# A change to a kernel

A Trainium2 kernel in raw Bass. Each change is traced through the code before it is run; then its result is given, and at the end why.

## The inputs

From the reference program:

~~~python
kernel_name = 'mk_decoder_postln_d2_seqx_r8_e9dd71'
~~~

The reference program's inputs, by name, type and shape:

~~~text
x: float32 [4, 256, 256]
ctx_1024: float32 [4, 256, 128]
fside_BxSx2_0: float32 [4, 256, 2]
L0_attn_Wq: float32 [256, 1024]
L0_attn_Wk: float32 [256, 1024]
L0_attn_Wv: float32 [256, 2048]
L0_attn_Wg: float32 [256, 2048]
L0_attn_Ws: float32 [256, 1024]
L0_attn_Wo: float32 [2048, 256]
L0_attn_g_norm_weight: float32 [128]
L0_xattn_in_proj_w: float32 [256, 128]
L0_xattn_conv_w: float32 [256, 4]
L0_xattn_conv_b: float32 [256]
L0_xattn_x_proj_w: float32 [40, 256]
L0_xattn_dt_proj_w: float32 [256, 8]
L0_xattn_dt_proj_b: float32 [256]
L0_xattn_A_log: float32 [256, 16]
L0_xattn_D: float32 [256]
L0_ffn_w_router: float32 [64, 256]
L0_ffn_wg: float32 [64, 256, 176]
L0_ffn_wv: float32 [64, 256, 176]
L0_ffn_wo: float32 [64, 176, 256]
L0_ffn_swg: float32 [256, 176]
L0_ffn_swv: float32 [256, 176]
L0_ffn_swo: float32 [176, 256]
L1_attn_wq: float32 [256, 256]
L1_attn_bq: float32 [256]
L1_attn_wk: float32 [256, 256]
L1_attn_bk: float32 [256]
L1_attn_wv: float32 [256, 256]
L1_attn_bv: float32 [256]
L1_attn_wo: float32 [256, 256]
L1_attn_bo: float32 [256]
L1_xattn_Wq: float32 [256, 256]
L1_xattn_Wkv: float32 [128, 512]
L1_xattn_Wout: float32 [256, 256]
L1_xattn_bout: float32 [256]
L1_ffn_c_fc: float32 [256, 1024]
L1_ffn_c_proj: float32 [256, 1024]
~~~

## The kernel

This version passes the check below. Parts that the changes do not touch are left out, as marked.

~~~python
from contextlib import ExitStack
import numpy as np
import concourse.bass as bass
from concourse import mybir
F32 = mybir.dt.float32
BF16 = mybir.dt.bfloat16
ALU = mybir.AluOpType
ACT = mybir.ActivationFunctionType
AX = mybir.AxisListType
P = 128
B, T, D = 4, 256, 256
TOK = B * T
TILES = TOK // P
KD = D // P
LN_EPS = 1e-5
H, DK, DV, M = 16, 64, 128, 64
PAIRS = H // 2
CLAMP = 32.0
CTX = 128
DI, DS, DR, DC = 256, 16, 8, 4
ET = DI // P
XD = DR + 2 * DS
E, TOPK, F = 64, 6, 176
FH = F // 2
SC = E + 2
NJ = 4
NBLK = -(-((TOK * TOPK + E * (P - 1)) // P) // NJ) * NJ
LEAST_GROUPS = TOK * TOPK // P // NJ
ROUND = 1.5 * 2.0 ** 23
LH = 16
LB = P // (D // LH)
KVW = P + LB
XH, XD_H = 32, 8
XPAIRS = XH // 2
SLOT = 64
Q_PARTS, K_PARTS = (0, 0, 1, 0, 1, 2), (0, 1, 0, 2, 1, 0)
SHIFT = 6 * XD_H
GH = P // (2 * XD_H)
GAP = P // 2 - XD_H
VW = 3 * GAP + 2 * XD_H
XGROUPS = XH // GH
GP = GH // 2
ITEMS = B * GP
HF = 4 * D
KH = HF // P
TURN = dict(x1=0, x2=1, att0=2, x3=3, x4=4)
def at(i, per, c):
    return i * per + c
def build(nc, a, out):
    with ExitStack() as ctx:
        mem = [ctx]
        def sb(name, shape, dt=F32):
            return mem[-1].enter_context(nc.sbuf_tensor(name, shape, dt))
        def sem(name):
            return ctx.enter_context(nc.semaphore(name))
        ps = ctx.enter_context(nc.psum_tensor("ps", [P, 8, 512], F32))
        PJ, AB, X, Y = 0, 2, 4, 6
# ... lines 58 to 230 left out
        x_dram = nc.dram_tensor("x_dram", (TOK, D), F32).ap()
        y_dram = nc.dram_tensor("y_dram", (NBLK * P, D), F32).ap()
        x_dbl_dram = nc.dram_tensor("x_dbl_dram", (XD, TOK), F32).ap()
        x_loaded = sem("x_loaded")
        const_loaded = sem("const_loaded")
        const_set = sem("const_set")
        qks_loaded = sem("qks_loaded")
# ... lines 238 to 369 left out
        def bank(n, a=0, b=512):
            return ps[:, n, a:b]
        def pair(n):
            return ps[:, n:n + 2, :].rearrange("p a b -> p (a b)")
        def used_groups(engine):
            engine.wait_ge(groups_known, 1)
            return engine.value_load(groups[0:1, 0:1], min_val=LEAST_GROUPS, max_val=NBLK // NJ)
        def last_used_group(engine):
            engine.wait_ge(groups_known, 1)
            return engine.value_load(groups[0:1, 1:2], min_val=LEAST_GROUPS - 1, max_val=NBLK // NJ - 1)
        @block.sync
        def _(sp):
# ... lines 382 to 388 left out
            for dst, src in ((ident, "ident"), (tri, "tri"), (gn_half, "gnorm")):
                sp.dma_start(dst[:], a[src]).then_inc(const_loaded, 16)
            sp.dma_start(w_vg[:], a["wvg"][0]).then_inc(vg_loaded, 16)
            sp.dma_start(w_o[:], a["wo"][0]).then_inc(wo_loaded, 16)
# ... lines 393 to 405 left out
            def scan_rows(i, j):
                row = DR + 2 * i + j
                for dst, r in ((b_row, row), (c_row, row + DS)):
                    src = x_dbl_dram[bass.ds(r, 1), :].to_broadcast([P, TOK])
                    sp.dma_start(dst[:, j, :], src).then_inc(bc_loaded[j], 16)
            for j in range(2):
                scan_rows(0, j)
            def loads(i, last):
                sp.wait_ge(proj_ready, at(i, 14, 14))
                sp.dma_start(w_vg[:], a["wvg"][bass.ds(i + 1, 1)].rearrange("a p k n -> (a p) k n")).then_inc(vg_loaded, 16)
                if not last:
                    sp.wait_ge(proj_ready, at(i, 14, 20))
                    sp.dma_start(w_qks[:], a["wqks"][bass.ds(i + 2, 1)].rearrange("a p k n -> (a p) k n")).then_inc(qks_loaded, 16)
                sp.wait_ge(mixed_ready, at(i, 4, 4))
                sp.dma_start(w_o[:], a["wo"][bass.ds(i + 1, 1)].rearrange("a p k n -> (a p) k n")).then_inc(wo_loaded, 16)
                for j in range(2):
                    sp.wait_ge(read_out, at(i, 4, 2 * j + 2))
                    scan_rows(i + 1, j)
# ... lines 424 to 439 left out
            def store_y(i, j):
                sp.wait_ge(down_copied, at(i, NJ, j + 1) + TILES)
                rows = y_dram[bass.ds((i * NJ + j) * P, P), :]
                sp.dma_start(rows, y_out[:, j, :]).then_inc(y_stored[j], 16)
            def expert_of(i, j):
                return sp.value_load(expert_row[0:1, bass.ds(i * NJ + j, 1)], min_val=0, max_val=E - 1)
            def load_up(e, j):
                sp.dma_start(w_gv[:, j], a["w_gv"][bass.ds(e, 1)].rearrange("a p k n -> (a p) k n")).then_inc(w_loaded[j], 16)
            def load_down(e, j):
                sp.dma_start(w_dn[:, j], a["w_dn"][bass.ds(e, 1)].rearrange("a p k n -> (a p) k n")).then_inc(dn_loaded[j], 16)
            for j in range(NJ):
                e = expert_of(0, j)
                load_up(e, j)
                load_down(e, j)
            used = used_groups(sp)
            with sp.Fori(1, used) as i:
                for j in range(NJ):
                    sp.wait_ge(gv_ready, at(i, NJ, j + 1) + TILES - NJ)
                    load_up(expert_of(i, j), j)
                for j in range(NJ):
                    store_y(i - 1, j)
                    load_down(expert_of(i, j), j)
            for j in range(NJ):
                store_y(used - 1, j)
            sp.wait_ge(normed, 24)
            for dst, src in ((l_wq, "l_wq"), (l_wkv, "l_wkv"), (l_wo, "l_wo"), (l_bq, "l_bq"), (head_mask, "head_mask")):
                sp.dma_start(dst[:], a[src]).then_inc(layer_loaded, 16)
            sp.dma_start(l_bkv[:], a["l_bkv"].to_broadcast([P, 2 * D])).then_inc(layer_loaded, 16)
            sp.dma_start(l_bo[:], a["l_bo"].to_broadcast([P, D])).then_inc(layer_loaded, 16)
            sp.wait_ge(normed, 32)
            for dst, src in ((f_in, "f_in"), (f_out, "f_out")):
                sp.dma_start(dst[:], a[src]).then_inc(layer_loaded, 16)
            sp.wait_ge(normed, 48)
            sp.dma_start(out.rearrange("b (t p) d -> p (b t) d", p=P), xres[:]).then_inc(x_stored, 16)
            sp.wait_ge(x_stored, 32)
        @block.tensor
        def _(pe):
            mm = nc.tensor.matmul
            def project_qks(i, first):
                pe.wait_ge(qks_loaded, at(i, 16, 16))
                for n in range(6):
                    part, half = n // 2, n % 2
                    if n < 2:
                        if not first:
                            pe.wait_ge(gate_ready, at(i - 1, 8, 7 + n))
                    elif n < 4:
                        pe.wait_ge(qk_copied, at(i, 4, n - 1))
                    else:
                        pe.wait_ge(qk_copied, at(i, 4, n - 1))
                    for k in range(KD):
                        last = mm(bank(PJ + n % 2), w_qks[:, k, part * P:(part + 1) * P],
                                  xT[:, k, half * 512:(half + 1) * 512], start=(k == 0), stop=(k == KD - 1))
                    last.then_inc(proj_ready, 1)
            def step(i, last_pair):
                pe.wait_ge(qk_copied, at(i, 4, 4))
                for n in range(8):
                    b, h = n // 2, n % 2
                    if n >= 2:
                        pe.wait_ge(scores_masked, at(i, 8, n - 1))
                    r = slice(64 * h, 64 * h + 64)
                    c = b * T
                    mm(ps[:, AB + n % 2, 0:256], kT[r, c:c + P], qT[r, c:c + 256], start=True, stop=True)
                    mm(ps[:, AB + n % 2, 256:384], kT[r, c + P:c + 256], qT[r, c + P:c + 256],
                       start=True, stop=True).then_inc(scores_ready, 1)
                pe.wait_ge(eT_ready, at(i, 2, 2))
                pe.wait_ge(const_loaded, 48)
                pe.wait_ge(mixed_added, at(i, 4, 1))
                for n in range(2):
                    for t in range(4):
                        c = (4 * n + t) * P
                        last = nc.tensor.transpose(ps[:, X + n, t * P:(t + 1) * P], eT[:, c:c + P], ident[:])
                    last.then_inc(e_turned, 1)
                pe.wait_ge(lnz_ready, at(i, 1, 1))
                for n in range(2):
                    for t in range(4):
                        c = (4 * n + t) * P
                        last = nc.tensor.transpose(ps[:, Y + n, t * P:(t + 1) * P], zT[:, c:c + P], ident[:])
                    last.then_inc(z_turned, 1)
                pe.wait_ge(vg_loaded, at(i, 16, 16))
                def project_vg(t):
                    if t < 2:
                        pe.wait_ge(s_clipped, at(i, 2, t + 1))
                    else:
                        pe.wait_ge(gate_ready, at(i, 8, t - 1))
                    for k in range(KD):
                        last = mm(bank(PJ + t % 2), xT[:, k, t * P:(t + 1) * P], w_vg[:, k, :],
                                  start=(k == 0), stop=(k == KD - 1))
                    last.then_inc(proj_ready, 1)
                project_vg(0)
                project_vg(1)
                pe.wait_ge(e_copied, at(i, 2, 2))
                pe.wait_ge(scores_masked, at(i, 8, 8))
                for b in range(B):
                    for h in range(2):
                        n = 2 * b + h
                        m = slice(M * h, M * h + M)
                        o0 = ps[:, X + b // 2, (b % 2) * 256 + M * h:(b % 2) * 256 + M * h + M]
                        o1 = ps[:, X + b // 2, (b % 2) * 256 + P + M * h:(b % 2) * 256 + P + M * h + M]
                        mm(o0, aT[:, n, 0:P], e_tok[:, 2 * b, m], start=True, stop=True)
                        mm(o1, aT[:, n, P:256], e_tok[:, 2 * b, m], start=True, stop=False)
                        last = mm(o1, aT[:, n, 256:384], e_tok[:, 2 * b + 1, m], start=False, stop=True)
                last.then_inc(slots_ready, 1)
                for t in range(2, TILES):
                    project_vg(t)
                pe.wait_ge(w_ready, at(i, 1, 1))
                pe.wait_ge(zi_ready, at(i, 2, 2))
                for n in range(2):
                    for t in range(4):
                        r = 4 * n + t
# ... lines 549 to 551 left out
                def read(n):
                    b, h = n // 2, n % 2
                    if n % 4 == 0:
                        pe.wait_ge(wT_copied, at(i, 2, n // 4 + 1))
                    if n >= 2:
                        pe.wait_ge(read_masked, at(i, 8, n - 1))
                    r = slice(64 * h, 64 * h + 64)
                    c = b * T
                    mm(ps[:, AB + n % 2, 0:256], eT[r, c:c + P], wT[r, c:c + 256], start=True, stop=True)
                    mm(ps[:, AB + n % 2, 256:384], eT[r, c + P:c + 256], wT[r, c + P:c + 256],
                       start=True, stop=True).then_inc(read_ready, 1)
                def mix(n):
                    b, h = n // 2, n % 2
                    pe.wait_ge(read_masked, at(i, 8, n + 1))
                    vh = slice(DV * h, DV * h + DV)
                    o0 = ps[:, X + b, DV * h:DV * h + DV]
                    o1 = ps[:, X + b, 256 + DV * h:256 + DV * h + DV]
                    mm(o0, aT[:, n, 0:P], v[:, 2 * b, vh], start=True, stop=True)
                    mm(o1, aT[:, n, P:256], v[:, 2 * b, vh], start=True, stop=False)
                    last = mm(o1, aT[:, n, 256:384], v[:, 2 * b + 1, vh], start=False, stop=True)
                    if h == 1:
                        last.then_inc(o_ready, 1)
                read(0)
                for n in range(8):
                    if n < 7:
                        read(n + 1)
                    mix(n)
                if not last_pair:
                    project_qks(i + 1, False)
                pe.wait_ge(wo_loaded, at(i, 16, 16))
                def turn(b):
                    pe.wait_ge(o_gated, at(i, 4, b + 1))
                    if b >= 2:
                        pe.wait_ge(oT_copied, at(i, 4, b - 1))
                    for h in range(2):
                        for t in range(2):
                            last = nc.tensor.transpose(ps[:, AB + b % 2, (2 * h + t) * P:(2 * h + t + 1) * P],
                                                       on[:, 2 * (2 * b + t) + h, :], ident[:])
                    last.then_inc(o_turned, 1)
                def project_out(b):
                    pe.wait_ge(oT_copied, at(i, 4, b + 1))
                    if b >= 2:
                        pe.wait_ge(mixed_added, at(i, 4, b))
                    for t in range(2):
                        for h in range(2):
                            c = (2 * b + t) * P
                            last = mm(ps[:, X + b % 2, 256 * t:256 * t + 256], oT[:, h, c:c + P], w_o[:, h, :],
                                      start=(h == 0), stop=(h == 1))
                    last.then_inc(mixed_ready, 1)
                turn(0)
                for b in range(B):
                    if b < 3:
                        turn(b + 1)
                    project_out(b)
            pe.wait_ge(scan_consts, 48)
            for e in range(ET):
                for half in range(2):
                    mm(bank(X + 2 * e + half), w_in[:, e * P:(e + 1) * P], ctxT[:, half * 512:(half + 1) * 512],
                       start=True, stop=True).then_inc(scan_mm, 1)
            pe.wait_ge(x_loaded, 16)
            project_qks(0, True)
            pe.wait_ge(scan_consts, 96)
            pe.wait_ge(u_ready, 2)
            for half in range(2):
                for e in range(ET):
                    last = mm(ps[0:XD, X + half, :], xp_w[:, e, :], u[:, e, half * 512:(half + 1) * 512],
                              start=(e == 0), stop=(e == ET - 1))
                last.then_inc(scan_mm, 1)
            pe.wait_ge(x_dbl_copied, 2)
            for e in range(ET):
                for half in range(2):
                    mm(bank(X + 2 * e + half), dt_w[:, e * P:(e + 1) * P], x_dbl[0:DR, half * 512:(half + 1) * 512],
                       start=True, stop=True).then_inc(scan_mm, 1)
            pe.wait_ge(scan_act, 10)
            with pe.Fori(0, PAIRS - 1) as i:
                step(i, False)
            step(PAIRS - 1, True)
            def turn_x(n):
                for b in range(B):
                    pe.wait_ge(normed, 8 * n + 2 * b + 2)
                    for k in range(KD):
                        for t in range(2):
                            last = nc.tensor.transpose(ps[:, b, k * 256 + t * P:k * 256 + (t + 1) * P],
                                                       xres[:, 2 * b + t, k * P:(k + 1) * P], ident[:])
                    last.then_inc(x_turned, 1)
            for b in range(B):
                pe.wait_ge(y_gated, b + 1)
                for t in range(2):
                    for e in range(ET):
                        last = nc.tensor.transpose(ps[:, X + b, t * 256 + e * P:t * 256 + (e + 1) * P],
                                                   v[:, 2 * b + e, t * P:(t + 1) * P], ident[:])
                last.then_inc(y_turned, 1)
            turn_x(1)
            pe.wait_ge(moe_consts, 64)
            for t in range(TILES):
                if t % 2 == 0:
                    pe.wait_ge(xT_copied, t // 2 + 1)
                if t == 0:
                    pe.wait_ge(y_residual, 1)
                for k in range(KD):
                    last = mm(ps[:, X, t * E:(t + 1) * E], xT[:, k, t * P:(t + 1) * P], w_router[:, k, :],
                              start=(k == 0), stop=(k == KD - 1))
            last.then_inc(route_mm, 1)
            pe.wait_ge(route_vec, 2)
            pe.wait_ge(pool_set, 3)
            for t in range(TILES):
                for q in range(t + 1):
                    last = mm(ps[:, X + 1, t * E:(t + 1) * E], ones_bf[:] if q < t else tri_bf[:], chosen_bf[:, q, :],
                              start=(q == 0), stop=(q == t))
            for t in range(TILES):
                last = mm(ps[:, Y, 0:E], ones_bf[:], chosen_bf[:, t, :], start=(t == 0), stop=(t == TILES - 1))
            last.then_inc(route_mm, 1)
            pe.wait_ge(route_vec, 3)
            nc.tensor.transpose(ps[0:1, Y, 0:P], blk_expert[:], ident[:]).then_inc(route_mm, 1)
            for n in range(TILES * TOPK):
                pe.wait_ge(hot_ready, 2 * n + 2)
                mm(ps[:, Y + 1, 0:NBLK], row_hot[:, n % 4, :], blk_hot[:, n % 4, :], start=(n == 0),
                   stop=(n == TILES * TOPK - 1)).then_inc(hot_used, 1)
            def gate_up(n, j, x_of, w):
                for k in range(KD):
                    last = mm(ps[:, 2 * j + 1, 0:2 * F], x_of(k), w[:, k, :], start=(k == 0), stop=(k == KD - 1))
                last.then_inc(gv_ready, 1)
            def turn_hid(n, j):
                pe.wait_ge(hid_ready, n + 1)
                for f in range(2):
                    last = nc.tensor.transpose(ps[0:FH, 2 * j + 1, f * P:(f + 1) * P], hid[:, j, f * FH:(f + 1) * FH], ident[:])
                last.then_inc(hid_turned, 1)
            def down(n, j, w):
                pe.wait_ge(hidT_copied, n + 1)
                for f in range(2):
                    last = mm(ps[:, 2 * j + 1, 256:512], hidT[:, j, f * P:(f + 1) * P], w[:, f, :], start=(f == 0),
                              stop=(f == 1))
                last.then_inc(down_ready, 1)
# ... lines 685 to 696 left out
            def turn_g(i, j):
                pe.wait_ge(gathered[j], at(i, 16, 16))
                for k in range(KD):
                    last = nc.tensor.transpose(ps[:, 2 * j, k * P:(k + 1) * P], xg[:, j, k * P:(k + 1) * P], ident[:])
                last.then_inc(xg_turned, 1)
            def group(i, last_group):
                def up_g(j):
                    pe.wait_ge(xgT_copied, at(i, NJ, j + 1))
                    pe.wait_ge(w_loaded[j], at(i, 16, 16))
                    pe.wait_ge(down_copied, at(i, NJ, j + 1) + TILES - NJ)
                    gate_up(i * NJ + (j + TILES), j, lambda k: xgT[:, j, k * P:(k + 1) * P], w_gv[:, j])
                def down_g(j):
                    pe.wait_ge(dn_loaded[j], at(i, 16, 16))
                    down(i * NJ + (j + TILES), j, w_dn[:, j])
                    if not last_group:
                        turn_g(i + 1, j)
                for j in range(NJ):
# ... lines 714 to 726 left out
            def copy_x_wait(n):
                pe.wait_ge(xT_copied, 4 * TURN[f"x{n}"] + 4)
# ... lines 729 to 773 left out
            def turn_att(src):
                for b in range(B):
                    pe.wait_ge(kv_masked, B * KD + 2 * b + 2)
                    for k in range(KD):
                        for t in range(2):
                            last = nc.tensor.transpose(ps[:, 4 + b, k * 256 + t * P:k * 256 + (t + 1) * P],
                                                       src[:, 2 * b + t, k * P:(k + 1) * P], ident[:])
                    last.then_inc(x_turned, 1)
            def project_att(n, w):
                for t in range(TILES):
                    if n == 0:
                        pe.wait_ge(xT_copied, 4 * TURN["att0"] + t // 2 + 1)
                    if t >= 4:
                        pe.wait_ge(attended, 8 * n + t - 3)
                    for k in range(KD):
                        last = mm(ps[:, t % 4, 0:D], xT[:, k, t * P:(t + 1) * P], w[:, k, :], start=(k == 0),
                                  stop=(k == KD - 1))
                    last.then_inc(proj_out_ready, 1)
# ... lines 792 to 806 left out
            def turn_heads(n, m):
                for bank_n, src, copied in ((0, q_st, qsT_copied), (1, k_st, ksT_copied)):
                    pe.wait_ge(copied, at(m, 1, 1))
                    for t in range(TILES):
                        last = nc.tensor.transpose(bank(bank_n).bitcast(BF16)[:, t * P:(t + 1) * P],
                                                   src[:, t, bass.ds(n * 2, 2), :].rearrange("p a b -> p (a b)"),
                                                   ident_bf[:])
                    last.then_inc(heads_turned, 1)
            def rows(n, j, batches):
                pe.wait_ge(qsT_copied, at(n, 1, 2))
                pe.wait_ge(ksT_copied, at(n, 1, 2))
                for b in batches:
                    pe.wait_ge(rows_maxed, at(n, 4, b + 1))
                    for h in range(2):
                        r = slice(SLOT * h, SLOT * h + SLOT)
                        for q in range(2):
                            c = b * T + q * P
                            last = mm(ps[:, 4 + 2 * (b % 2) + h, q * 256:(q + 1) * 256], qsT[r, j, c:c + P],
                                      ksT[r, j, b * T:(b + 1) * T], start=True, stop=True)
                    last.then_inc(rows_ready, 1)
# ... lines 827 to 853 left out
            def attend(g, last_group):
                for it in range(ITEMS):
                    if it < ITEMS - 1:
                        columns(g, it + 1)
                    elif not last_group:
                        columns(g + 1, 0)
                    if last_group and it == GP:
                        pe.wait_ge(ternary, 2)
                        mm(ps[:, 0, 0:2], ones[:, 0:P], f_sum[:], start=True, stop=True).then_inc(f_total, 1)
                    values(g, it)
                    if it // GP == B - 1 and not last_group:
                        turn_heads((g + 1) * GP + it % GP, (g + 1) * GP + it % GP + XPAIRS)
            turn_heads(0, 0)
# ... lines 867 to 886 left out
            def up(t):
                if t % 2 == 0:
                    pe.wait_ge(part_cast, 9 + 2 * B + t // 2 + 1)
                if t >= 2:
                    pe.wait_ge(h_relu, 2 * t - 3)
                for n in range(2):
                    for j in range(3):
                        for k in range(KD):
                            last = mm(bank(2 * (t % 2) + n), x_part[:, j, k, t * P:(t + 1) * P],
                                      q_in[:, k, n * 512:(n + 1) * 512], start=(j == 0 and k == 0),
                                      stop=(j == 2 and k == KD - 1))
                last.then_inc(h_ready, 1)
            def turn_h(t):
                pe.wait_ge(hq_ready, t + 1)
                if t >= 2:
                    pe.wait_ge(hqT_copied, t - 1)
                for k in range(KH):
                    last = nc.tensor.transpose(ps[:, 4 + t % 2, :].bitcast(BF16)[:, k * P:(k + 1) * P],
                                               hid_q[:, t % 2, k * P:(k + 1) * P], ident_bf[:])
                last.then_inc(hq_turned, 1)
            def down_f(t):
                pe.wait_ge(hqT_copied, t + 1)
                if t >= 2:
                    pe.wait_ge(f_added, t - 1)
                for k in range(KH):
                    last = mm(ps[:, 6 + t % 2, 0:D], hid_q[:, 2 + t % 2, k * P:(k + 1) * P], q_out[:, k, :],
                              start=(k == 0), stop=(k == KH - 1))
                last.then_inc(f_out_ready, 1)
# ... lines 915 to 922 left out
        def _(pool):
            nc.gpsimd.memset(x_pad[:, :, :, 0:DC - 1], 0.0).then_inc(pool_set, 1)
            nc.gpsimd.memset(blank[:], 0.0).then_inc(pool_set, 1)
            G = nc.gpsimd
# ... lines 927 to 929 left out
                def drive_of(n):
                    j, e = n // 2, n % 2
                    pool.wait_ge(bc_loaded[j], at(i, 32, 32))
                    pool.wait_ge(scanned, at(i, 4, n + 1))
                    G.tensor_tensor(drive[:, n % 2], du[:, e], b_row[:, j], ALU.mult).then_inc(drive_ready, 1)
                def read_of(n):
                    j, e = n // 2, n % 2
                    pool.wait_ge(scanned, at(i, 4, n + 3))
                    G.tensor_tensor(state[:, n % 2], state[:, n % 2], c_row[:, j], ALU.mult).then_inc(read_out, 1)
                    pool.wait_ge(read_out, at(i, 4, n + 1))
                    pool.wait_ge(y_added, at(i, 4, n + 1))
                    G.tensor_tensor(y[:, e], y[:, e], state[:, n % 2], ALU.add).then_inc(y_added, 1)
# ... lines 942 to 958 left out
            def gather(i, j, first):
                if not first:
                    pool.wait_ge(xg_turned, at(i - 1, NJ, j + 1))
                    pool.wait_ge(gathered[j], at(i, 16, 0))
                G.tensor_copy(tok_cur[:, j:j + 1], tok_of[:, bass.ds(i * NJ + j, 1)]).then_inc(tok_picked, 1)
                pool.wait_ge(tok_picked, at(i, NJ, j + 1))
                pool.sem_inc(gather_due, 1)
                G.indirect_dma_start(xg[:, j, :], None, x_dram, bass.IndirectOffsetOnAxis(ap=tok_cur[:, j:j + 1], axis=0)
                                     ).then_inc(gathered[j], 16)
# ... lines 968 to 990 left out
            def place_v(g, it):
                b = it // GP
                pool.wait_ge(pv_ready, at(g, ITEMS, it + 1))
                G.tensor_copy(v_win[:, it % 2, :, :, GAP:GAP + XD_H],
                              x_v[:, 2 * b:2 * b + 2, bass.ds(g * (GP * 2 * XD_H) + it % GP * 2 * XD_H, 2 * XD_H)
                                  ].rearrange("p t (h d) -> p t h d", h=2)).then_inc(v_placed, 1)
# ... lines 997 to 1000 left out
        def _(act):
            def f(out, in_, func, **kw):
                return nc.scalar.activation(out, in_, func, **kw)
            def copy_qk(i, pieces):
                for n in pieces:
                    act.wait_ge(proj_ready, at(i, 14, n + 1))
                    dst = (qT, kT)[n // 2]
                    f(dst[:, (n % 2) * 512:(n % 2) * 512 + 512], bank(PJ + n % 2), ACT.Copy).then_inc(qk_copied, 1)
            def exp_slots(i):
                for n in range(2):
                    act.wait_ge(s_clipped, at(i, 2, n + 1))
                    f(eT[:, n * 512:(n + 1) * 512], sT[:, n * 512:(n + 1) * 512], ACT.Exp).then_inc(eT_ready, 1)
            def log_sums(i):
                act.wait_ge(zT_ready, at(i, 1, 1))
                f(zT[:], zT[:], ACT.Ln).then_inc(lnz_ready, 1)
            def rms(i):
                act.wait_ge(squares_read, at(i, 4, 4))
                f(lnv[:], ss[:], ACT.Ln, scale=1.0 / DV, bias=eps_col[:]).then_inc(act_step, 1)
                act.wait_ge(act_step, at(i, 1, 2))
                f(rstd[:], lnv[:], ACT.Exp, scale=-0.5).then_inc(rstd_ready, 1)
            def decay_of(i, n):
                j, e = n // 2, n % 2
                act.wait_ge(a_picked, at(i, 1, 1))
                act.wait_ge(scanned, at(i, 4, n + 1))
                f(decay[:, n % 2], delta[:, e], ACT.Exp, scale=a_cur[:, e, j:j + 1]).then_inc(decay_ready, 1)
            def step(i, last_pair):
                for n in range(2):
                    act.wait_ge(e_turned, at(i, 2, n + 1))
                    f(e_tok[:, 4 * n:4 * n + 4, :].rearrange("p a b -> p (a b)"), bank(X + n),
                      ACT.Copy).then_inc(e_copied, 1)
                for n in range(2):
                    act.wait_ge(z_turned, at(i, 2, n + 1))
                    f(zi[:, 4 * n:4 * n + 4, :].rearrange("p a b -> p (a b)"), bank(Y + n), ACT.Exp,
                      scale=-1.0).then_inc(zi_ready, 1)
                def values_and_gate(t):
                    act.wait_ge(proj_ready, at(i, 14, 7 + t))
                    f(v[:, t, :], bank(PJ + t % 2, 0, 256), ACT.Copy)
                    f(th[:, t, :], bank(PJ + t % 2, 256, 512), ACT.Tanh, scale=0.5).then_inc(tanh_ready, 1)
                decay_of(i, 0)
                for t in range(4):
                    values_and_gate(t)
                act.wait_ge(slots_shifted, at(i, 1, 1))
                f(pe_[:], okn[:], ACT.Exp, scale=DK ** -0.5).then_inc(slots_exp, 1)
                for t in range(4, 6):
                    values_and_gate(t)
                decay_of(i, 1)
                for t in range(6, TILES):
                    values_and_gate(t)
                for n in range(2):
                    act.wait_ge(w_turned, at(i, 2, n + 1))
                    f(wT[:, n * 512:(n + 1) * 512], bank(Y + n), ACT.Copy).then_inc(wT_copied, 1)
                decay_of(i, 2)
                for b in range(B):
                    act.wait_ge(o_ready, at(i, 4, b + 1))
                    if b >= 2:
                        act.wait_ge(squares_read, at(i, 4, b - 1))
                    f(sq[:, b % 2].rearrange("p a b -> p (a b)"), bank(X + b), ACT.Square).then_inc(squares_ready, 1)
                if not last_pair:
                    copy_qk(i + 1, range(2))
                nc.scalar.preload_act_table_set("natural_log_exp_and_others")
                rms(i)
                if not last_pair:
                    copy_qk(i + 1, range(2, 4))
                decay_of(i, 3)
                if not last_pair:
                    exp_slots(i + 1)
                for b in range(B):
                    act.wait_ge(o_turned, at(i, 4, b + 1))
                    f(oT[:, :, 2 * b * P:(2 * b + 2) * P], bank(AB + b % 2).rearrange("p (h t) -> p h t", h=2), ACT.Copy,
                      scale=gn_half[:]).then_inc(oT_copied, 1)
                if not last_pair:
                    log_sums(i + 1)
            act.wait_ge(const_set, 2)
# ... lines 1074 to 1086 left out
            exp_slots(0)
            act.wait_ge(const_loaded, 48)
            nc.scalar.mul(gn_half[:], gn_half[:], 0.5).then_inc(act_step, 1)
            for half in range(2):
# ... lines 1091 to 1106 left out
            with act.Fori(0, PAIRS - 1) as i:
                step(i, False)
            step(PAIRS - 1, True)
            def norm_scale(n):
                nc.scalar.preload_act_table_set("natural_log_exp_and_others")
                act.wait_ge(ln_moments, n + 1)
                f(ln_var[:], moments[:, :, 1], ACT.Ln, bias=eps_col[:]).then_inc(ln_scale, 1)
                act.wait_ge(ln_scale, 2 * n + 1)
                f(ln_rstd[:], ln_var[:], ACT.Exp, scale=-0.5).then_inc(ln_scale, 1)
            def copy_xT(n):
                for b in range(B):
                    act.wait_ge(x_turned, 4 * TURN[f"x{n}"] + b + 1)
                    f(xT[:, :, b * 256:(b + 1) * 256], bank(b).rearrange("p (k t) -> p k t", k=KD),
                      ACT.Copy).then_inc(xT_copied, 1)
# ... lines 1121 to 1129 left out
            def g_tanh_of(n, j):
                act.wait_ge(gv_ready, n + 1)
                f(g_th[:, j, :], ps[:, 2 * j + 1, 0:F], ACT.Tanh, scale=0.5).then_inc(g_tanh, 1)
            def hidT_of(n, j):
                act.wait_ge(hid_turned, n + 1)
                f(hidT[:, j, :], ps[0:FH, 2 * j + 1, 0:2 * P], ACT.Copy).then_inc(hidT_copied, 1)
# ... lines 1136 to 1140 left out
            def xgT_of(i, j, first):
                act.wait_ge(xg_turned, at(i, NJ, j + 1))
                if not first:
                    act.wait_ge(gv_ready, at(i, NJ, j + 1) + TILES - NJ)
                f(xgT[:, j, :], ps[:, 2 * j, 0:KD * P], ACT.Copy).then_inc(xgT_copied, 1)
            def group(i, last_group):
                for j in range(NJ):
                    g_tanh_of(i * NJ + (j + TILES), j)
                    if j >= 2:
                        hidT_of(i * NJ + (j - 2 + TILES), j - 2)
                for j in range(NJ):
                    if j + 2 < NJ:
                        hidT_of(i * NJ + (j + 2 + TILES), j + 2)
                    if not last_group:
                        xgT_of(i + 1, j, False)
            for j in range(NJ):
# ... lines 1157 to 1161 left out
            def hqT_of(t):
                act.wait_ge(hq_turned, t + 1)
                if t >= 2:
                    act.wait_ge(f_out_ready, t - 1)
                f(hid_q[:, 2 + t % 2], ps[:, 4 + t % 2, :].bitcast(BF16), ACT.Copy).then_inc(hqT_copied, 1)
# ... lines 1167 to 1185 left out
            def copy_attT(n):
                for b in range(B):
                    act.wait_ge(x_turned, 4 * TURN[f"att{n}"] + b + 1)
                    f(xT[:, :, b * 256:(b + 1) * 256], bank(4 + b).rearrange("p (k t) -> p k t", k=KD),
                      ACT.Copy).then_inc(xT_copied, 1)
# ... lines 1191 to 1205 left out
            def copy_q(m, j):
                act.wait_ge(heads_turned, at(m, 2, 1))
                f(qsT[:, j], bank(0).bitcast(BF16), ACT.Copy).then_inc(qsT_copied, 1)
# ... lines 1209 to 1213 left out
            def probs(g, it):
                act.wait_ge(cols_ready, at(g, ITEMS, it + 1))
                f(probT[:, 2 * (it % 2):2 * (it % 2) + 2].rearrange("p a k n -> p (a k n)"), pair(4 + 2 * (it % 2)),
                  ACT.Exp, scale=XD_H ** -0.5).then_inc(prob_ready, 1)
# ... lines 1218 to 1248 left out
            hqT_of(TILES - 1)
            norm_scale(5)
        @block.vector
        def _(dve):
            V = nc.vector
            V.memset(ones[:], 1.0).then_inc(const_set, 1)
            V.memset(eps_col[:], LN_EPS).then_inc(const_set, 1)
            dve.wait_ge(const_set, 2)
            CHAIN = 5
            dve.sem_inc(scanned, 2)
            dve.sem_inc(mixed_added, 1)
            dve.sem_inc(acc_free, 2)
            dve.sem_inc(rows_maxed, 2)
            steps = [0]
            def then(ins):
                steps[0] += 1
                ins.then_inc(chain, 1)
                dve.wait_ge(chain, steps[0])
            def clip_slots(i):
                for n in range(2):
                    dve.wait_ge(proj_ready, at(i, 14, 5 + n))
                    V.tensor_scalar(sT[:, n * 512:(n + 1) * 512], bank(PJ + n % 2), CLAMP, -CLAMP,
                                    ALU.min, ALU.max).then_inc(s_clipped, 1)
            def sum_slots(i):
                dve.wait_ge(eT_ready, at(i, 2, 2))
                for b in range(B):
                    last = V.tensor_tensor_scan(zT[:, b * T:(b + 1) * T], ones[:], eT[:, b * T:(b + 1) * T], 0.0,
                                                ALU.mult, ALU.add)
                last.then_inc(zT_ready, 1)
            def scan(i, n):
                j, e = n // 2, n % 2
                dve.wait_ge(decay_ready, at(i, 4, n + 1))
                dve.wait_ge(drive_ready, at(i, 4, n + 1))
                dve.wait_ge(y_added, at(i, 4, n + 1))
                for b in range(B):
                    c = slice(b * T, (b + 1) * T)
                    last = V.tensor_tensor_scan(state[:, n % 2, c], decay[:, n % 2, c], drive[:, n % 2, c], 0.0,
                                                ALU.mult, ALU.add)
                last.then_inc(scanned, 1)
            def stats_of(t):
                then(V.bn_stats(stats[:, t, :], xres[:, t, :]))
                ins = V.bn_aggr(moments[:, t, :], stats[:, t, :])
                if t == TILES - 1:
                    ins.then_inc(ln_moments, 1)
            def step(i, last_pair):
                for n in range(8):
                    dve.wait_ge(scores_ready, at(i, 8, n + 1))
                    V.tensor_tensor(aT[:, n, :], ps[:, AB + n % 2, 0:384], tri[:], ALU.mult).then_inc(scores_masked, 1)
                def gate(t):
                    dve.wait_ge(tanh_ready, at(i, 8, t + 1))
                    V.scalar_tensor_tensor(out=th[:, t, :], in0=th[:, t, :], scalar=1.0,
                                           in1=bank(PJ + t % 2, 256, 512), op0=ALU.add,
                                           op1=ALU.mult).then_inc(gate_ready, 1)
                gate(0)
                gate(1)
                dve.wait_ge(slots_ready, at(i, 1, 1))
                dve.wait_ge(zi_ready, at(i, 2, 2))
                okf = okn[:].rearrange("p a b -> p (a b)")
                zif = zi[:].rearrange("p a b -> p (a b)")
                V.tensor_tensor(okf, pair(X), zif, ALU.mult).then_inc(vec_step, 1)
                dve.wait_ge(vec_step, at(i, CHAIN, 1))
                V.tensor_reduce(okmax[:], okn[:], AX.X, ALU.max).then_inc(vec_step, 1)
                gate(2)
                dve.wait_ge(vec_step, at(i, CHAIN, 2))
                V.tensor_tensor(okn[:], okn[:], okmax[:].unsqueeze(2).to_broadcast([P, TILES * 2, M]),
                                ALU.subtract).then_inc(slots_shifted, 1)
                gate(3)
                dve.wait_ge(slots_exp, at(i, 1, 1))
                V.tensor_reduce(psum_[:], pe_[:], AX.X, ALU.add).then_inc(vec_step, 1)
                gate(4)
                dve.wait_ge(vec_step, at(i, CHAIN, 3))
                V.reciprocal(psum_[:], psum_[:]).then_inc(vec_step, 1)
                V.tensor_tensor(pe_[:].rearrange("p a b -> p (a b)"), pe_[:].rearrange("p a b -> p (a b)"), zif,
                                ALU.mult).then_inc(vec_step, 1)
                gate(5)
                dve.wait_ge(vec_step, at(i, CHAIN, 5))
                V.tensor_tensor(okn[:], pe_[:], psum_[:].unsqueeze(2).to_broadcast([P, TILES * 2, M]),
                                ALU.mult).then_inc(w_ready, 1)
                scan(i, 0)
                for t in range(6, TILES):
                    gate(t)
                scan(i, 1)
                for n in range(8):
                    dve.wait_ge(read_ready, at(i, 8, n + 1))
                    V.tensor_tensor(aT[:, n, :], ps[:, AB + n % 2, 0:384], tri[:], ALU.mult).then_inc(read_masked, 1)
                scan(i, 2)
                for b in range(B):
                    dve.wait_ge(squares_ready, at(i, 4, b + 1))
                    V.tensor_reduce(ss[:, 4 * b:4 * b + 4], sq[:, b % 2], AX.X, ALU.add).then_inc(squares_read, 1)
                dve.wait_ge(rstd_ready, at(i, 1, 1))
                for b in range(B):
                    r = slice(4 * b, 4 * b + 4)
                    V.tensor_tensor(on[:, r, :], bank(X + b).rearrange("p (a b) -> p a b", a=4),
                                    rstd[:, r].unsqueeze(2).to_broadcast([P, 4, DV]), ALU.mult).then_inc(o_scaled, 1)
                for b in range(B):
                    r = slice(4 * b, 4 * b + 4)
                    dve.wait_ge(o_scaled, at(i, 4, b + 1))
                    V.tensor_tensor(on[:, r, :].rearrange("p a b -> p (a b)"), on[:, r, :].rearrange("p a b -> p (a b)"),
                                    th[:, 2 * b:2 * b + 2, :].rearrange("p a b -> p (a b)"),
                                    ALU.mult).then_inc(o_gated, 1)
                if not last_pair:
                    dve.wait_ge(decay_ready, at(i, 4, 4))
                    V.tensor_copy(a_cur[:], a_neg[:, :, bass.ds(2 * i + 2, 2)]).then_inc(a_picked, 1)
                    clip_slots(i + 1)
                    sum_slots(i + 1)
                scan(i, 3)
                for b in range(B):
                    dve.wait_ge(mixed_ready, at(i, 4, b + 1))
                    r = xres[:, 2 * b:2 * b + 2, :].rearrange("p a b -> p (a b)")
                    if b == 0:
                        dve.wait_ge(mixed_added, at(i, 4, 1))
                    V.tensor_tensor(r, r, bank(X + b % 2), ALU.add).then_inc(mixed_added, 1)
                    if last_pair:
                        dve.wait_ge(mixed_added, at(i, 4, b + 2))
                        stats_of(2 * b)
                        stats_of(2 * b + 1)
            dve.wait_ge(pool_set, 1)
            dve.wait_ge(scan_consts, 48)
            for e in range(ET):
                dve.wait_ge(inner_copied, 2 * e + 2)
                out = conv[:, e].rearrange("p (b t) -> p b t", b=B)
                for tap in range(DC):
                    x_tap = x_pad[:, e, :, tap:tap + T]
                    if tap == 0:
                        ins = V.tensor_scalar(out, x_tap, s_cols[:, e, 0:1], s_cols[:, e, DC:DC + 1], ALU.mult, ALU.add)
                    else:
                        dve.wait_ge(conv_step, 4 * e + tap)
                        ins = V.scalar_tensor_tensor(out=out, in0=x_tap, scalar=s_cols[:, e, tap:tap + 1], in1=out,
                                                     op0=ALU.mult, op1=ALU.add)
                    ins.then_inc(conv_step, 1)
            clip_slots(0)
            for e in range(ET):
                dve.wait_ge(scan_act, e + 1)
                V.tensor_scalar(aux[:, e], aux[:, e], 0.5, 0.5, ALU.mult, ALU.add).then_inc(conv_step, 1)
                dve.wait_ge(conv_step, 9 + e)
                V.tensor_tensor(u[:, e], aux[:, e], conv[:, e], ALU.mult).then_inc(u_ready, 1)
            sum_slots(0)
            dve.wait_ge(scan_act, 11)
            V.tensor_scalar(aux[:], conv[:], 1.0, None, ALU.add).then_inc(softplus_step, 1)
            dve.wait_ge(softplus_step, 1)
            dve.wait_ge(scan_act, 12)
            V.scalar_tensor_tensor(out=conv[:], in0=aux[:], scalar=-1.0, in1=conv[:], op0=ALU.add,
                                   op1=ALU.subtract).then_inc(softplus_step, 1)
            V.tensor_tensor(delta[:], delta[:], aux2[:], ALU.add).then_inc(softplus_step, 1)
            dve.wait_ge(softplus_step, 3)
            V.tensor_tensor(delta[:], delta[:], conv[:], ALU.subtract).then_inc(softplus_step, 1)
            dve.wait_ge(softplus_step, 4)
            V.tensor_tensor(du[:], delta[:], u[:], ALU.mult).then_inc(u_ready, 1)
            for e in range(ET):
                last = V.tensor_scalar(y[:, e], u[:, e], s_cols[:, e, DC + 2:DC + 3], None, ALU.mult)
            last.then_inc(u_ready, 1)
            dve.wait_ge(a_ready, 2)
            V.tensor_copy(a_cur[:], a_neg[:, :, 0:2]).then_inc(a_picked, 1)
            dve.wait_ge(x_loaded, 32)
            with dve.Fori(0, PAIRS - 1) as i:
                step(i, False)
            step(PAIRS - 1, True)
            def norm(n):
                dve.wait_ge(ln_scale, 2 * n + 2)
                then(V.scalar_tensor_tensor(out=ln_shift[:], in0=moments[:, :, 0], scalar=-1.0, in1=ln_rstd[:],
                                            op0=ALU.mult, op1=ALU.mult))
                for t in range(TILES):
                    V.tensor_scalar(xres[:, t, :], xres[:, t, :], ln_rstd[:, t:t + 1], ln_shift[:, t:t + 1],
                                    ALU.mult, ALU.add).then_inc(normed, 1)
            norm(0)
            dve.wait_ge(tanh_ready, TILES * PAIRS + 1)
            dve.wait_ge(y_added, 4 * PAIRS + 2)
            then(V.scalar_tensor_tensor(out=v[:], in0=th[:], scalar=1.0, in1=xres[:], op0=ALU.add, op1=ALU.mult))
            for b in range(B):
                V.tensor_tensor(v[:, 2 * b:2 * b + 2, :], v[:, 2 * b:2 * b + 2, :], y[:, :, b * T:(b + 1) * T],
                                ALU.mult).then_inc(y_gated, 1)
            for b in range(B):
                dve.wait_ge(y_turned, b + 1)
                r = xres[:, 2 * b:2 * b + 2, :].rearrange("p a b -> p (a b)")
                V.scalar_tensor_tensor(out=r, in0=bank(X + b), scalar=0.5, in1=r, op0=ALU.mult,
                                       op1=ALU.add).then_inc(y_residual, 1)
                dve.wait_ge(y_residual, b + 1)
                for t in range(2):
                    stats_of(2 * b + t)
            norm(1)
            dve.wait_ge(route_mm, 1)
            logits = bank(X).rearrange("p (t e) -> p t e", t=TILES)
            def per_tile(col, n):
                return col.unsqueeze(2).to_broadcast([P, TILES, n])
# ... lines 1433 to 1485 left out
            def hidden(n, j):
                dve.wait_ge(g_tanh, n + 1)
                V.scalar_tensor_tensor(out=g_th[:, j, :], in0=g_th[:, j, :], scalar=1.0, in1=ps[:, 2 * j + 1, 0:F],
                                       op0=ALU.add, op1=ALU.mult).then_inc(g_silu, 1)
                dve.wait_ge(g_silu, n + 1)
                V.tensor_tensor(hid[:, j, :], g_th[:, j, :], ps[:, 2 * j + 1, F:2 * F], ALU.mult).then_inc(hid_ready, 1)
# ... lines 1492 to 1547 left out
            def rotate_key(t):
                dve.wait_ge(xv_copied, t + 1)
                rotate(bank(t % 4, 0, 256), key_f32, key_rot, slice(t, t + 1), t, P)
            def rest(j):
                dve.wait_ge(part_cast, j + 1)
                V.tensor_tensor(key_f32[:], key_f32[:], key_part[:, j], ALU.subtract).then_inc(part_rest, 1)
            def stack(slot_n, j, parts, dst):
                V.tensor_copy(dst[:, :, :, slot_n * XD_H:(slot_n + 1) * XD_H],
                              parts[:, j].rearrange("p t (h d) -> p t h d", h=XH)).then_inc(stacked, 1)
# ... lines 1557 to 1580 left out
            def add_exp(n):
                m, c = n // 2, slice((n % 2) * 512, (n % 2) * 512 + 512)
                dve.wait_ge(elu_exp, n + 1)
                V.tensor_tensor(lqT[:, m, c], lqT[:, m, c], lq_low[:, n % 2, :], ALU.add).then_inc(elu_done, 1)
# ... lines 1585 to 1594 left out
            def finish_k(t):
                dve.wait_ge(elu_exp, 4 + t + 1)
                V.scalar_tensor_tensor(out=lk[:, t, :], in0=lk[:, t, :], scalar=0.0, in1=lk_low[:, t % 2, :], op0=ALU.max,
                                       op1=ALU.add).then_inc(elu_done, 1)
# ... lines 1599 to 1622 left out
            def add_att(n):
                for t in range(TILES):
                    dve.wait_ge(proj_out_ready, 8 * n + t + 1)
                    dve.wait_ge(bias_added, 8 * n + t + 1)
                    V.tensor_tensor(xres[:, t, :], xres[:, t, :], ps[:, t % 4, 0:D], ALU.add).then_inc(attended, 1)
                    dve.wait_ge(attended, 8 * n + t + 1)
                    stats_of(t)
# ... lines 1630 to 1665 left out
            def copy_k(n, j):
                dve.wait_ge(heads_turned, at(n + XPAIRS, 2, 2))
                V.tensor_copy(ksT[:, j], bank(1).bitcast(BF16)).then_inc(ksT_copied, 1)
            def divide(g, b):
                dve.wait_ge(pv_ready, at(g, ITEMS, (b + 1) * GP) + 2)
                then(V.reciprocal(x_den[:, b % 2], ps[P // 2:P, 2 + b % 2, 0:256]))
                rows = slice(P // 2 * (g % 2), P // 2 * (g % 2 + 1))
                V.tensor_tensor(xT[rows, g // 2, b * T:(b + 1) * T], ps[0:P // 2, 2 + b % 2, 0:256], x_den[:, b % 2],
                                ALU.mult).then_inc(acc_free, 1)
            def size_of(w, n):
                dve.wait_ge(layer_loaded, 272)
                V.tensor_reduce(f_sum[:, n:n + 1], w[:].rearrange("p a b -> p (a b)"), AX.X, ALU.add,
                                apply_absolute_value=True).then_inc(ternary, 1)
            def ternary_step(b):
                if b == 0:
                    dve.wait_ge(f_total, 1)
                    then(V.tensor_scalar(f_scale[:], ps[:, 0, 0:2], 1.0 / (D * HF), 1e-5, ALU.mult, ALU.max))
                    then(V.reciprocal(f_inv[:], f_scale[:]))
                    return
                n, w, q = ((0, f_in, q_in), (1, f_out, q_out))[b - 1]
                then(V.tensor_scalar(w[:], w[:], f_inv[:, n:n + 1], ROUND, ALU.mult, ALU.add))
                then(V.tensor_scalar(w[:], w[:], -ROUND, 1.0, ALU.add, ALU.min))
                V.tensor_scalar(q[:], w[:], -1.0, None, ALU.max).then_inc(ternary, 1)
# ... lines 1689 to 1720 left out
            def add_ffn(t):
                dve.wait_ge(f_out_ready, t + 1)
                V.scalar_tensor_tensor(out=xres[:, t, :], in0=ps[:, 6 + t % 2, 0:D], scalar=f_back[:, t % 2:t % 2 + 1],
                                       in1=xres[:, t, :], op0=ALU.mult, op1=ALU.add).then_inc(f_added, 1)
                dve.wait_ge(f_added, t + 1)
                stats_of(t)
# ... lines 1727 to 1732 left out
def host_layout(inp):
    g = {k: np.asarray(v) for k, v in inp.items()}
    x = g["x"].reshape(TOK, D)
    def kp(w):
        return w.reshape(-1, P, w.shape[-1]).transpose(1, 0, 2)
# ... lines 1738 to 1752 left out
    def ffn(gate, value, down):
        lead = gate.shape[:-2]
        gv = np.concatenate([gate, value], -1).reshape(*lead, KD, P, 2 * F)
        return np.moveaxis(gv, -3, -2), np.moveaxis(down.reshape(*lead, 2, FH, D), -3, -2)
# ... lines 1757 to 1760 left out
    out["iota"] = np.tile(np.arange(P, dtype=np.float32), (P, 1))
# ... lines 1762 to 1776 left out
def kernel(**inputs):
    from concourse import bacc
    from concourse.bass_utils import run_bass_kernel_spmd
    nc = bacc.Bacc("TRN2", target_bir_lowering=False, num_devices=1)
    arrays = {"in_" + name: array for name, array in host_layout(inputs).items()}
    args = {name[3:]: nc.dram_tensor(name, m.shape, mybir.dt.from_np(m.dtype), kind="ExternalInput").ap()
            for name, m in arrays.items()}
    out = nc.dram_tensor("out", (B, T, D), F32, kind="ExternalOutput").ap()
    build(nc, args, out)
    return run_bass_kernel_spmd(nc, [arrays], core_ids=[0]).results[0]["out"]
~~~

## The check

Each version is built for the chip and then run in the instruction-level simulator with its race detector on. The run must end, and the outputs must be finite and agree with the reference within bounds. A version can fail by a data race, a semaphore race, a deadlock, NaN or inf, wrong values, a read of memory that it has not written, or a refusal by the build. The simulator fills memory that was never written with NaN and refuses most reads of bytes that still belong to an earlier tile.

## Change 1, to the kernel above

~~~diff
--- before.py
+++ after.py
@@ -490,9 +490,9 @@
                         last = mm(bank(PJ + n % 2), w_qks[:, k, part * P:(part + 1) * P],
                                   xT[:, k, half * 512:(half + 1) * 512], start=(k == 0), stop=(k == KD - 1))
                     last.then_inc(proj_ready, 1)
-            def step(i, last_pair):
+            def scores(i, which):
                 pe.wait_ge(qk_copied, at(i, 4, 4))
-                for n in range(8):
+                for n in which:
                     b, h = n // 2, n % 2
                     if n >= 2:
                         pe.wait_ge(scores_masked, at(i, 8, n - 1))
@@ -501,6 +501,7 @@
                     mm(ps[:, AB + n % 2, 0:256], kT[r, c:c + P], qT[r, c:c + 256], start=True, stop=True)
                     mm(ps[:, AB + n % 2, 256:384], kT[r, c + P:c + 256], qT[r, c + P:c + 256],
                        start=True, stop=True).then_inc(scores_ready, 1)
+            def step(i, last_pair):
                 pe.wait_ge(eT_ready, at(i, 2, 2))
                 pe.wait_ge(const_loaded, 48)
                 pe.wait_ge(mixed_added, at(i, 4, 1))
@@ -603,6 +604,8 @@
                     if b < 3:
                         turn(b + 1)
                     project_out(b)
+                if not last_pair:
+                    scores(i + 1, range(8))
             pe.wait_ge(scan_consts, 48)
             for e in range(ET):
                 for half in range(2):
@@ -617,6 +620,8 @@
                     last = mm(ps[0:XD, X + half, :], xp_w[:, e, :], u[:, e, half * 512:(half + 1) * 512],
                               start=(e == 0), stop=(e == ET - 1))
                 last.then_inc(scan_mm, 1)
+            pe.wait_ge(const_loaded, 48)
+            scores(0, range(2))
             pe.wait_ge(x_dbl_copied, 2)
             for e in range(ET):
                 for half in range(2):
@@ -1290,10 +1295,11 @@
                 ins = V.bn_aggr(moments[:, t, :], stats[:, t, :])
                 if t == TILES - 1:
                     ins.then_inc(ln_moments, 1)
-            def step(i, last_pair):
+            def mask_scores(i):
                 for n in range(8):
                     dve.wait_ge(scores_ready, at(i, 8, n + 1))
                     V.tensor_tensor(aT[:, n, :], ps[:, AB + n % 2, 0:384], tri[:], ALU.mult).then_inc(scores_masked, 1)
+            def step(i, last_pair):
                 def gate(t):
                     dve.wait_ge(tanh_ready, at(i, 8, t + 1))
                     V.scalar_tensor_tensor(out=th[:, t, :], in0=th[:, t, :], scalar=1.0,
@@ -1362,6 +1368,8 @@
                         dve.wait_ge(mixed_added, at(i, 4, b + 2))
                         stats_of(2 * b)
                         stats_of(2 * b + 1)
+                if not last_pair:
+                    mask_scores(i + 1)
             dve.wait_ge(pool_set, 1)
             dve.wait_ge(scan_consts, 48)
             for e in range(ET):
@@ -1383,6 +1391,8 @@
                 dve.wait_ge(conv_step, 9 + e)
                 V.tensor_tensor(u[:, e], aux[:, e], conv[:, e], ALU.mult).then_inc(u_ready, 1)
             sum_slots(0)
+            dve.wait_ge(const_loaded, 48)
+            mask_scores(0)
             dve.wait_ge(scan_act, 11)
             V.tensor_scalar(aux[:], conv[:], 1.0, None, ALU.add).then_inc(softplus_step, 1)
             dve.wait_ge(softplus_step, 1)
~~~

### Trace

1. Hunks in order.
- PE: the score matmuls leave `step` for `scores(i, which)`. They use banks AB, AB+1 (2, 3), `kT`, `qT`, and semaphores `qk_copied`, `scores_masked`, `scores_ready`.
- PE `step` now begins at the `eT_ready` wait.
- PE step tail: `scores(i + 1, range(8))` when not the last pair.
- PE prologue: a `const_loaded` 48 wait and `scores(0, range(2))`, before the `x_dbl_copied` wait.
- DVE: the masking loop becomes `mask_scores(i)`, writing `aT` from banks 2 and 3 and `tri`.
- DVE step tail: `mask_scores(i + 1)` when not the last pair.
- DVE prologue: a `const_loaded` 48 wait and `mask_scores(0)`, after `sum_slots(0)` and before `scan_act` 11.

2. Are the operands of the early scores ready? `scores` begins with `pe.wait_ge(qk_copied, at(i, 4, 4))`, which is 4 for i=0. `project_qks(0, True)` has already waited `at(0, 4, 3)` = 3 and 4 for its pieces 4 and 5. So `qT` and `kT` are complete before the first score matmul, and this wait adds no stall.

3. Do banks 2 and 3 collide with other prologue work? `project_qks` uses `bank(PJ + n % 2)`, banks 0 and 1. The scan matmuls use `bank(X + 2 * e + half)`, banks 4 to 7, and the x_dbl product uses 4 and 5. The Trainium skill's PSUM page makes bank × quadrant the unit of collision. Banks 2 and 3 are used by the scores alone here, so that question closes.

4. Is `tri` loaded for the moved mask? SP loads ident, tri and gnorm with 16 increments each, total 48. `dve.wait_ge(const_loaded, 48)` needs all of them, so `tri` has landed. Whether `aT` shares bytes with prologue scratch such as `aux` cannot be told, because the allocations are left out.

5. Do the counts of score pieces match for i=0? On PE, `scores(0, range(2))` runs n=0 and n=1. Neither meets `if n >= 2`, and each pair ends in `.then_inc(scores_ready, 1)`. `scores_ready` is 2.
On DVE, `mask_scores(0)` loops `for n in range(8)`. n=0 waits `at(0, 8, 1)` = 1 and n=1 waits 2; both pass, and `scores_masked` becomes 2. n=2 waits for 3.

6. Which instruction makes `scores_ready` 3? `scores` is a new name with two call sites in the diff: the prologue with `range(2)`, and the tail of `step` with `range(8)` for i + 1. Unchanged left-out lines cannot call a name that did not exist before. The three left-out lines of PE `step` stand in the unchanged transposing loop after the `w_ready` wait. So pieces 2 to 7 of pair 0 are issued nowhere, and the next increment can come only from the tail of step(0).

7. Can PE reach that tail? After the two pieces it waits `x_dbl_copied` 2, issues the dt matmuls, waits `scan_act` 10 and enters step(0). Even if every wait up to there is met, step(0) holds `pe.wait_ge(scores_masked, at(i, 8, 8))`, which is 8 for i=0. `scores_masked` is 2 and rises only through `mask_scores(0)`. DVE stands at `scores_ready` 3.
PE may stop sooner: `gate(0)` follows the mask on DVE, and `project_vg(2)` needs it, though that lies after the `scores_masked` wait. Either way the tail is not reached.

8. Could a pre-increment cover the gap? `dve.sem_inc` is applied to `scanned`, `mixed_added`, `acc_free` and `rows_maxed` only. None touches `scores_ready` or `scores_masked`. The cycle stands: DVE needs a third score, and the only further scores lie behind a PE wait for eight masks.

9. The steady state, for completeness. The tail of step(0) would issue scores for pair 1. n=0 has no mask wait, while n=2 waits `at(1, 8, 1)` = 9, consistent with eight per pair had pair 0 been complete. Banks 2 and 3 were last read by ACT into `oT`, and `project_out(3)` waits `oT_copied` 4, so the new writes follow that read. `aT` for pair 1 is written after DVE waited `mixed_ready` for all four b, which PE issues after the mixes that read `aT`. At the last trip, step(6) issues pair 7 and step(7) issues none, so the tail itself balances.

10. Weighing. The tail move and the new operand waits hold up. The prologue issues two of eight score pieces for pair 0, while DVE masks eight and PE waits for eight. That stall occurs on every schedule. The hidden aliasing of `aT` is a possibility only. The forecast is a hang early in the run, with DVE held at `scores_ready` 3 and PE unable to pass `scores_masked` 8.

Verdict before the run: it deadlocks (chance of passing: 2 in 100).

### Result

The version deadlocked.

~~~text
DeadlockException: Deadlock detected!
simulate(): machine quiescent with 30 timeline(s) still parked — deadlock:
  core 0 I-3288: parked on SemWait { wait: SyncWait { sync_type: semaphore, id: 146, ant_name: Some("u_ready"), wait_mode: sem_ge_imm, wait_value: Some(4), wait_reg: None }, receive_overhead_ns: 8 }
  core 0 I-3919: parked on SemWait { wait: SyncWait { sync_type: semaphore, id: 150, ant_name: Some("softplus_step"), wait_mode: sem_ge_imm, wait_value: Some(1), wait_reg: None }, receive_overhead_ns: 8 }
  core 0 I-4747: parked on SemWait { wait: SyncWait { sync_type: semaphore, id: 112, ant_name: Some("scores_ready"), wait_mode: sem_ge_imm, wait_value: Some(3), wait_reg: None }, receive_overhead_ns: 7 }
[cut]
~~~

## Trying a fix

Steps 5 to 7 found it. `scores_ready` 3 is the wait of `mask_scores(0)` at n=2; `softplus_step` 1 and `u_ready` 4 need increments behind it on DVE. Pieces 2 to 7 are missing; after the dt matmuls they do not delay `delta`'s inputs.

~~~diff
--- before.py
+++ after.py
@@ -628,4 +628,5 @@
                     mm(bank(X + 2 * e + half), dt_w[:, e * P:(e + 1) * P], x_dbl[0:DR, half * 512:(half + 1) * 512],
                        start=True, stop=True).then_inc(scan_mm, 1)
+            scores(0, range(2, 8))
             pe.wait_ge(scan_act, 10)
             with pe.Fori(0, PAIRS - 1) as i:
~~~

Pair 0 now gets eight scores and eight masks, so DVE goes on to the softplus chain and PE can pass `scores_masked` 8 in `step`. Piece n waits for mask n-1, and DVE's masking needs nothing that PE issues later. The open risk is the left-out allocation: if `aT` shares bytes with live prologue scratch, masks 2 to 7 may race or spoil `aux`, `conv` or `delta`. The printed order otherwise holds. Chance of passing: 84 in 100.

The patched version passed the check.

The run confirms that pieces 2 to 7, issued before `step(0)`, cure the deadlock; it is no evidence for a chip, where the patched version was not run. Both hoists stay and no order is added beyond the existing bank waits. The forecast's "Piece n waits for mask n-1" is off by one: `at(i, 8, n - 1)` counts masks 0 to n-2. The run raised nothing on the forecast's `aT` risk.

## Why change 1 failed

The rule comes from the code: every wait value needs an increment that does not itself depend on that wait. Before the change, one loop in PE's `step` issued all eight pieces for the eight masks in DVE's `step`, so each pair was balanced inside its own trip.

A chip would hang too (not run): the wait cannot be satisfied on any schedule, and the Trainium skill's page on debugging hangs lists unsatisfiable semaphore waits as a cause of hangs.

The trace in hindsight. Steps 5, 6 and 8 and the counts in step 7 decided it, and they hold.

Step 7's aside that PE may stop sooner offers `project_vg(2)`, but, as the step itself says, that comes after the `scores_masked` wait, so it is no example of a sooner stop. A possible one is `e_copied` 2, which in the printed code ACT signals only in its own `step`; ACT is likely parked on `softplus_step` 1 in left-out prologue lines. The printed message does not name PE's wait.

The `aT` aliasing doubt in step 4 rested on left-out allocations. The patched version keeps the same early masks into `aT`, and the check raised nothing there.

To carry over. When a producer loop is split into partial calls and hoisted ahead of a loop, add up the pieces issued before the consumer's first full pass, and check that no missing piece lies behind a wait on that consumer.
